# Layer norms, attention, routed LoRA, WKV mixing and a mixture of experts

A Trainium2 kernel in raw Bass, and a series of changes to it. Each change is traced through the code, then its result is given.

The kernel takes eight sequences through layer norm, attention, routed LoRA, WKV mixing and a mixture of experts. All engines walk one list of named pieces made by `opening` and `timeline`, and each engine runs the pieces that its own table holds. One `timeline(q, i, n)` overlaps three sequences: attention steps of `i` beside LoRA, WKV and gating of `q`, then 32 expert blocks of `q` beside the tail of `i` and the score maxima of `n`. TensorE fills eight PSUM banks, VectorE and ScalarE empty them, GpSimd computes the inverse roots and part of the bf16 splitting, and SyncE issues the DMAs. Semaphores whose targets `at(b, k, of)` grow with the sequence order the engines and dependent work within one engine, while each engine's queue issues its own pieces in order.

## The inputs

The reference program's inputs, by name, type and shape:

~~~text
L0_attn_x: float32 [8, 512, 128]
L0_attn_qkv_w: float32 [384, 128]
L0_attn_qkv_b: float32 [384]
L0_attn_out_w: float32 [128, 128]
L0_attn_out_b: float32 [128]
L0_ffn_base_w: float32 [128, 128]
L0_ffn_base_b: float32 [128]
L0_ffn_lora_A: float32 [128, 8]
L0_ffn_lora_B: float32 [8, 8, 128]
L0_ffn_router_w: float32 [8, 128]
L0_ffn_router_b: float32 [8]
L1_attn_time_decay: float32 [128]
L1_attn_time_mix_k: float32 [1, 1, 128]
L1_attn_time_mix_v: float32 [1, 1, 128]
L1_attn_time_mix_r: float32 [1, 1, 128]
L1_attn_Wk: float32 [128, 128]
L1_attn_Wv: float32 [128, 128]
L1_attn_Wr: float32 [128, 128]
L1_attn_Wo: float32 [128, 128]
L1_attn_ln_g: float32 [128]
L1_attn_ln_b: float32 [128]
L1_ffn_W_gate: float32 [128, 8]
L1_ffn_W1: float32 [8, 128, 512]
L1_ffn_b1: float32 [8, 512]
L1_ffn_W2: float32 [8, 512, 128]
L1_ffn_b2: float32 [8, 128]
~~~

## The kernel

This version passes the check below. Parts that the changes do not touch are left out, as marked.

~~~python
from contextlib import ExitStack
import numpy as np
import concourse.bass as bass
from concourse import mybir
F32 = mybir.dt.float32
BF16 = mybir.dt.bfloat16
ALU = mybir.AluOpType
ACT = mybir.ActivationFunctionType
AX = mybir.AxisListType
P = 128
BATCH, SEQ, D = 8, 512, 128
NT = SEQ // P
HEADS, DH = 16, 8
HG = 4
GROUPS = HEADS // HG
EXPERTS, HID = 8, 512
HB = HID // P
RANK, LORA_E = 8, 8
LORA_SCALE = 16.0 / RANK
EPS = 1e-5
WKV_EPS = 1e-8
SLOTS = [(0, 0), (0, 1), (1, 0), (1, 1), (0, 2), (2, 0)]
BIAS_ROW = DH * len(SLOTS)
MAX_ROW = BIAS_ROW + 3 * NT
CONST_ROWS = 3 * NT + 2
UNITS = HEADS * NT
LEAD = 16
STEPS = GROUPS * NT
BANK_MAX = (0, 1)
BANK_EXP = (2, 3)
BANK_OUT = 4
BANK_A, BANK_B, BANK_C = 5, 6, 7
EARLY_STEPS = 2
FILL = """lora_mm lora_stats - lora_norm_out lora_res - - wkv_norm - wkv_t
    wkv_mix1 wkv_k wkv_v wkv_den wkv_num wkv_gate wkv_inv - - wkv_out
    wkv_stats wkv_res moe_norm moe_t moe_gate moe_top moe_exp moe_share""".split()
LORA = "lora_t lora_route lora_logits lora_exp lora_outer lora_outer_t".split()
FINISH = ["moe_sum_t", "moe_sum_stats", "moe_res"]
UNITS_E = EXPERTS * HB
BESIDE = {2: (("head_norm3", "i"),), 3: (("heads_t", "i"),), 4: (("attn_mm", "i"),), 5: (("attn_stats", "i"),),
          7: (("attn_res", "i"),), 9: (("lora_norm", "i"),),
          **{11 + 2 * k: ((f, "i"),) for k, f in enumerate(LORA)}}
PREPARE = {12: ("pre_stats",), 15: ("pre_norm",), 19: ("pre_t",), 20: ("qk_mm",), 21: ("qk_scale",),
           22: ("v_mm", "qk_hi"), 24: ("qk_mid",), 26: ("store_parts",)}
ROWS_AT = {0: (0,), **{HB * e - 3: (e,) for e in range(1, EXPERTS)}}
LAST_FROM = 10
FIRST_MAX = 7
def timeline(q, i, n):
    seq = {"q": q, "i": i, "n": n}
    yield "loads", i, n
    started = UNITS_E - LAST_FROM - len(LORA) if i is None else 0
    slots = iter([[(f if k >= started else "-", q, None)] + [(p, n, None) for p in PREPARE.get(k, ())] for k, f in enumerate(FILL)])
    for s in range(EARLY_STEPS, STEPS):
        for h4 in range(HG):
            yield "score", i, (s, h4)
            if h4 % 2:
                yield from next(slots)
            if h4 == 1 and s % NT == 1 and s > NT:
                yield "head_t", i, s // NT - 1
        yield from step_end(i, s)
    yield "share_t", q, None
    yield "weigh", i, STEPS - 1
    yield "stacks", n, None
    yield "head_out", i, GROUPS - 1
    yield "v_bias", n, None
    u = 0
    for k in range(UNITS_E):
        yield "expert", q, k
        if k == 1:
            yield "head_t", i, GROUPS - 1
        if n is not None or k < LAST_FROM:
            for name, who in BESIDE.get(k, ()):
                yield name, seq[who], None
        else:
            yield (LORA + FILL)[k - LAST_FROM], i, None
        if k >= FIRST_MAX:
            left = HG * NT + LEAD - u
            for _ in range(min(left, 2 if left > UNITS_E - k else 1)):
                yield "score_max", n, u
                u += 1
                if u == HG * NT + LEAD // 2:
                    yield "max_t", n, 0
    yield "expert_sum", q, None
    finish = iter([(f, q, None) for f in FINISH])
    for s in range(EARLY_STEPS):
        for h4 in range(HG):
            yield "score", n, (s, h4)
            if h4 % 2 and (f := next(finish, None)):
                yield f
        yield from step_end(n, s)
def step_end(i, s):
    if s > 0:
        yield "weigh", i, s - 1
    if s % NT == 0 and s > 0:
        yield "head_out", i, s // NT - 1
    if s % NT == 1 and s > NT:
        yield "head_norm", i, s // NT - 1
    if s % NT == 2 and s // NT + 1 < GROUPS:
        yield "max_t", i, s // NT + 1
def opening():
    for name in ("first_load", "pre_stats", "pre_norm", "pre_t", "qk_mm", "qk_scale", "v_mm", "qk_hi", "v_bias", "qk_mid",
                 "store_parts", "stacks"):
        yield name, 0, None
    for u in range(HG * NT + LEAD):
        yield "score_max", 0, u
        if u + 1 == HG * NT + LEAD // 2:
            yield "max_t", 0, 0
    for s in range(EARLY_STEPS):
        for h4 in range(HG):
            yield "score", 0, (s, h4)
        yield from step_end(0, s)
    yield "tables", 0, None
def row_bank(b):
    return BANK_MAX[0] if isinstance(b, int) and b >= BATCH - 2 else BANK_C
def run_pieces(order, pieces):
    for name, seq, arg in order:
        if seq is not None and name in pieces:
            pieces[name](seq, arg) if arg is not None else pieces[name](seq)
def rounds(eng, pieces):
    run_pieces(opening(), pieces)
    run_pieces(timeline(None, 0, 1), pieces)
    with eng.Fori(0, BATCH - 2) as q:
        run_pieces(timeline(q, q + 1, q + 2), pieces)
    run_pieces(timeline(BATCH - 2, BATCH - 1, None), pieces)
    run_pieces(timeline(BATCH - 1, None, None), pieces)
def at(b, k, of):
    return b * of + k
def layer_norms_attention_lora_wkv_moe_kernel(nc, t):
    ctx = ExitStack()
    with ctx:
        def sb(name, shape, dt=F32):
            return ctx.enter_context(nc.sbuf_tensor(name, shape, dt))
        def sem(name):
            return ctx.enter_context(nc.semaphore(name))
        ps = ctx.enter_context(nc.psum_tensor("ps", [P, 8, SEQ], F32))
        def bank4(n, w=D):
            return ps[:, n, 0:NT * w].rearrange("p (t w) -> p t w", t=NT)
# ... lines 138 to 170 left out
        LN = ("a", "ao", "b", "bo", "c", "co", "d", "do")
# ... lines 172 to 224 left out
        share_rest = sb("share_rest", [P, NT, EXPERTS])
        share_parts = sb("share_parts", [P, NT, P], BF16)
        share_t = sb("share_t", [P, SEQ], BF16)
        share_row = sb("share_row", [P, 2, SEQ])
        hidden = sb("hidden", [P, 2, SEQ])
        b1_col = hidden[:].rearrange("p k n -> p (k n)")[:, 0:UNITS_E * 3 * EXPERTS].rearrange(
            "p (n c) -> p n c", c=3 * EXPERTS)
        moe_t = sb("moe_t", [P, SEQ])
        result = sb("result", [P, NT, D])
        names = [f"{a}_{n}" for n in LN for a in ("stats", "moments", "vareps", "rstd", "normed")]
        names += """loaded_pre loaded_attn loaded cleared_stacks pool_consts cleared consts_ready skip_mm x_skip_loaded skip_sum skip_hi skip_rest skip_done td_done
            x_loaded out_stored res_a res_b res_c res_d
            ht_a_mm ht_a qk_mm v_mm qk_scaled qk_hi qk_rest1 qk_mid qk_lo v_done parts_stored
            stacks_loaded s1_ready s1_used max_mm max_hi_s max_lo_s mrow0 mrow1
            s2_ready probs_done pv_done ov_done heads_t_s heads_mm inv_s heads_s heads_all_mm heads_all_s
            attn_mm attn_s
            ht_b_mm ht_b rm_mm logits_s rmax_s rshift_s rexp_s rsum_s rinv_s gating_s mid_s outer_s
            outer_mm outer_t_s lora_mm
            c_var1 c_vareps2 c_rstd2 xs_mm xs_s delta_s mix_s wkv_k_mm wkv_v_mm wkv_r_mm expk_s expr_s kv_s
            den_s num_s deneps_s denr_s winv_s wkv_s wkvo_mm
# ... lines 245 to 247 left out
        S = {n: sem(n) for n in names}
# ... lines 249 to 255 left out
        loads = [
            (wo[:], t["wo"]), (bo[:], t["bo"].partition_broadcast(P)),
            (w_rm[:, 0:LORA_E], t["route_w"]), (w_rm[:, LORA_E:], t["lora_a"]),
            (b_route[:], t["route_b"].partition_broadcast(P)), (w_base[:], t["base_w"]),
            (lora_b[0:LORA_E * RANK, :], t["lora_b"]), (lora_b[LORA_E * RANK:LORA_E * RANK + 1, :], t["base_b"]),
            (decay[:], t["decay"]), (ln_g[:], t["ln_g"]), (ln_b[:], t["ln_b"]),
            (mix_k[:], t["mix_k"]), (mix_v[:], t["mix_v"]), (mix_r[:], t["mix_r"]),
            (wkk[:], t["wkk"]), (wkv_[:], t["wkv"]), (wkr[:], t["wkr"]), (wko[:], t["wko"]),
            (w_gate[:], t["w_gate"]), (b1[:], t["b1"]),
            (b2x3[0:8, :], t["b2"]), (b2x3[8:16, :], t["b2"]), (b2x3[16:24, :], t["b2"]),
            (pick[:], t["pick"]),
            (w1[:], t["w1"].rearrange("e d h -> d e h")),
            (w2[:], t["w2"].rearrange("e (n p) d -> p (e n) d", p=P)),
        ]
        LOADED_PRE, LOADED_ATTN, LOADED = (16 * len(x) for x in (loads_pre, loads_attn, loads))
        SLOT_DMAS = 2 * len(SLOTS) + 1
        def unit(u):
            return u // (HG * NT), u // NT % HG + u // (HG * NT) * HG, u % NT
        @block.sync
        def _(sp):
            def fetch(dst, b, done):
                sp.dma_start(dst[:], t["x"][bass.ds(b, 1), :, :].rearrange("o (t p) d -> p (o t) d", p=P)
                             ).then_inc(S[done], 16)
            def loads_x(i, n=None):
                if i is not None:
                    if not isinstance(i, int) or i > 0:
                        sp.wait_ge(S["res_a"], at(i, 0, 1))
                    fetch(x_skip, i, "x_skip_loaded")
                if n is not None:
                    sp.wait_ge(S["normed_a"], at(n, 0, 1))
                    fetch(x_in, n, "x_loaded")
            def store_parts(b):
                for i, n in ((0, 1), (1, 2)):
                    sp.wait_ge(S["qk_lo"], at(b, n, 2))
                    sp.wait_ge(S["qk_mid"], at(b, n, 2))
                    sp.dma_start(t["parts"][i].rearrange("k p n -> p k n"), qk_parts[i][:]
                                 ).then_inc(S["parts_stored"], 16)
            def build_stacks(b):
                sp.wait_ge(S["parts_stored"], at(b, 1, 1) * 32)
                if not isinstance(b, int) or b > 0:
                    sp.wait_ge(S["pv_done"], at(b - 1, STEPS, STEPS))
                for s, pair in enumerate(SLOTS):
                    for i, stack in ((0, q_stack), (1, k_stack)):
                        sp.dma_start(stack[DH * s:DH * s + DH, :, :],
                                     t["parts"][i, pair[i]].rearrange("(h d) n -> d h n", d=DH)
                                     ).then_inc(S["stacks_loaded"], 16)
                sp.dma_start(q_stack[MAX_ROW:MAX_ROW + 2, :, :], t["q_rows"][3 * NT:3 * NT + 2]
                             ).then_inc(S["stacks_loaded"], 16)
            def max_rows(b, g):
                dst = q_stack[:, HG * g:HG * g + HG, :]
                sp.wait_ge(S["max_lo_s"], at(b, g + 1, GROUPS))
                for k, src in ((0, max_hi), (1, max_lo)):
                    sp.dma_start(dst[MAX_ROW + k:MAX_ROW + k + 1].rearrange("p h (i c) -> p (h i) c", c=P),
                                 src[:, g % 2, :]).then_inc(S[f"mrow{g % 2}"], 16)
            def store(b):
                sp.wait_ge(S["res_d"], at(b, 1, 1))
                sp.dma_start(t["out"][bass.ds(b, 1), :, :].rearrange("o (t p) d -> p (o t) d", p=P), result[:]
                             ).then_inc(S["out_stored"], 16)
            def first_loads(b):
                fetch(x_in, b, "x_loaded")
                for dst, src in loads_pre:
                    sp.dma_start(dst, src).then_inc(S["loaded_pre"], 16)
                sp.wait_ge(S["cleared_stacks"], 2)
                for dst, src in loads_attn:
                    sp.dma_start(dst, src).then_inc(S["loaded_attn"], 16)
                for dst, src in loads:
                    sp.dma_start(dst, src).then_inc(S["loaded"], 16)
            rounds(sp, {"first_load": first_loads, "loads": loads_x,
                        "store_parts": store_parts, "stacks": build_stacks, "max_t": max_rows, "moe_res": store})
            sp.wait_ge(S["out_stored"], 16 * (BATCH + 1))
        @block.gpsimd
        def _(pool):
            pool.memset(eps[:], EPS)
            pool.memset(minus_half[:], -0.5).then_inc(S["pool_consts"], 1)
            pool.memset(lora_b[:], 0.0)
            pool.memset(k_stack[:].bitcast(mybir.dt.uint32), 0).then_inc(S["cleared_stacks"], 1)
            pool.memset(v_aug[:], 0.0)
            pool.memset(share_parts[:], 0.0)
            pool.memset(outer[:], 0.0)
            pool.memset(skip_parts[:], 0.0)
            pool.memset(b1_col, 0.0)
            pool.memset(xs_t[:, 0:1], 0.0).then_inc(S["cleared"], 1)
            pool.wait_ge(S["pool_consts"], 1)
            def rsqrt(b, n):
                pool.wait_ge(S[f"moments_{n}"], at(b, 1, 1))
                pool.tensor_tensor(var_eps[n][:], moments[n][:, :, 1], eps[:], ALU.add
                                   ).then_inc(S[f"vareps_{n}"], 1)
                pool.wait_ge(S[f"vareps_{n}"], at(b, 1, 1))
                pool.tensor_tensor(rstd[n][:], var_eps[n][:], minus_half[:], ALU.pow
                                   ).then_inc(S[f"rstd_{n}"], 1)
            def rsqrt_twice(b):
                pool.wait_ge(S["rstd_c"], at(b, 1, 1))
                pool.tensor_tensor(var1[:], moments["c"][:, :, 1], rstd["c"][:], ALU.mult).then_inc(S["c_var1"], 1)
                pool.wait_ge(S["c_var1"], at(b, 1, 2))
                pool.tensor_tensor(var1[:], var1[:], rstd["c"][:], ALU.mult).then_inc(S["c_var1"], 1)
                pool.wait_ge(S["c_var1"], at(b, 2, 2))
                pool.tensor_tensor(var1[:], var1[:], eps[:], ALU.add).then_inc(S["c_vareps2"], 1)
                pool.wait_ge(S["c_vareps2"], at(b, 1, 1))
                pool.tensor_tensor(rstd2[:], var1[:], minus_half[:], ALU.pow).then_inc(S["c_rstd2"], 1)
                pool.wait_ge(S["c_rstd2"], at(b, 1, 2))
                pool.tensor_tensor(rstd12[:], rstd2[:], rstd["c"][:], ALU.mult).then_inc(S["c_rstd2"], 1)
            def split_rest(b):
                for i in range(2):
                    pool.wait_ge(S["qk_hi"], at(b, i + 1, 2))
                    pool.tensor_tensor(qk_rest[i][:], qk[i][:], qk_parts[i][:, 0, :], ALU.subtract
                                       ).then_inc(S["qk_rest1"], 1)
            def split_low(b):
                for i in range(2):
                    pool.wait_ge(S["qk_mid"], at(b, i + 1, 2))
                    pool.tensor_tensor(qk_parts[i][:, 2, :], qk_rest[i][:], qk_parts[i][:, 1, :], ALU.subtract
                                       ).then_inc(S["qk_lo"], 1)
            def lora_res(b):
                rsqrt(b, "c")
                rsqrt_twice(b)
            rounds(pool, {
                "pre_stats": lambda b: rsqrt(b, "a"), "qk_hi": split_rest, "qk_mid": split_low,
                "attn_stats": lambda b: rsqrt(b, "ao"), "attn_res": lambda b: rsqrt(b, "b"),
                "lora_stats": lambda b: rsqrt(b, "bo"), "lora_res": lora_res,
                "wkv_stats": lambda b: rsqrt(b, "co"), "wkv_res": lambda b: rsqrt(b, "d"),
                "moe_sum_stats": lambda b: rsqrt(b, "do")})
        @block.scalar
        def _(act):
            def transposed(b, n):
                act.wait_ge(S[f"ht_{n}_mm"], at(b, 1, 1))
                act.activation(h_t[n][:], ps[:, {"a": BANK_MAX[0], "b": BANK_B, "d": BANK_C}[n], :], ACT.Copy
                               ).then_inc(S[f"ht_{n}"], 1)
            def high(b):
                for i in range(2):
                    act.wait_ge(S["qk_scaled"], at(b, i + 1, 2))
                    act.activation(qk_parts[i][:, 0, :], qk[i][:], ACT.Copy).then_inc(S["qk_hi"], 1)
            def middle(b):
                for i in range(2):
                    act.wait_ge(S["qk_rest1"], at(b, i + 1, 2))
                    act.activation(qk_parts[i][:, 1, :], qk_rest[i][:], ACT.Copy).then_inc(S["qk_mid"], 1)
            def exps(b, where):
                s, h = where
                if s >= 2 and h == 0:
                    act.wait_ge(S["pv_done"], at(b, s - 1, STEPS))
                n = HG * s + h
                act.wait_ge(S["s2_ready"], at(b, n + 1, UNITS))
                act.activation(probs[:, s % 2, h, :], ps[:, BANK_EXP[n % 2], :], ACT.Exp
                               ).then_inc(S["probs_done"], 1)
            def head_out(b, g):
                act.wait_ge(S["pv_done"], at(b, NT * (g + 1), STEPS))
                act.activation(heads_t[:], ps[:, BANK_OUT, :], ACT.Copy).then_inc(S["heads_t_s"], 1)
            def heads_transposed(b):
                act.wait_ge(S["heads_all_mm"], at(b, 1, 1))
                act.activation(heads_all_t[:], ps[:, BANK_A, :], ACT.Copy).then_inc(S["heads_all_s"], 1)
            def route_exps(b):
                act.wait_ge(S["rshift_s"], at(b, 1, 1))
                act.activation(route_exp[:], shifted[:], ACT.Exp).then_inc(S["rexp_s"], 1)
            def outer_transposed(b):
                act.wait_ge(S["outer_mm"], at(b, 1, 1))
                act.activation(outer_t[:], ps[:, BANK_A, :], ACT.Copy).then_inc(S["outer_t_s"], 1)
            def wkv_transposed(b):
                act.wait_ge(S["xs_mm"], at(b, 1, 1))
                act.activation(xs_t[:, 1:], ps[:, BANK_B, :], ACT.Identity, bias=ln_b[:], scale=ln_g[:]
                               ).then_inc(S["xs_s"], 1)
            def exp_keys(b):
                act.wait_ge(S["wkv_k_mm"], at(b, 1, 1))
                act.activation(exp_k[:], ps[:, BANK_C, :], ACT.Exp).then_inc(S["expk_s"], 1)
            def exp_receptance(b):
                act.wait_ge(S["wkv_r_mm"], at(b, 1, 1))
                act.activation(exp_r[:], ps[:, BANK_C, :], ACT.Exp, scale=-1.0).then_inc(S["expr_s"], 1)
            def gate_exps(b):
                act.wait_ge(S["gshift_s"], at(b, 1, 1))
                act.activation(gate_exp[:], gate_sh[:], ACT.Exp).then_inc(S["gexp_s"], 1)
            def shares_transposed(b):
                act.wait_ge(S["share_mm"], at(b, 1, 1))
                act.activation(share_t[:], ps[:, BANK_B, :].bitcast(BF16)[:, 0:SEQ], ACT.Copy
                               ).then_inc(S["share_t_s"], 1)
            def share_rows(b, k):
                for e in ROWS_AT.get(k, ()):
                    act.wait_ge(S["row_mm"], at(b, e + 1, EXPERTS))
                    if e >= 2:
                        act.wait_ge(S["hidden_s"], at(b, HB * (e - 1), UNITS_E))
                    act.activation(share_row[:, e % 2, :], ps[:, row_bank(b), :], ACT.Copy).then_inc(S["row_s"], 1)
            def expert_sum(b):
                act.wait_ge(S["y_mm"], at(b, 1, 1))
                act.activation(moe_t[:], ps[:, BANK_OUT, :], ACT.Copy).then_inc(S["y_s"], 1)
            def tables(b):
                act.wait_ge(S["loaded"], LOADED)
                act.activation(td[:], decay[:], ACT.Exp).then_inc(S["td_done"], 1)
            rounds(act, {
# ... lines 440 to 447 left out
        def _(pe):
            def mm(out, lhs, rhs, start=True, stop=True, **kw):
                return pe.matmul(out, lhs, rhs, start=start, stop=stop, skip_group_check=True, **kw)
            def tables(b):
                pe.wait_ge(S["loaded"], LOADED)
                pe.wait_ge(S["consts_ready"], 1)
                for n in range(EXPERTS * HB):
                    last = mm(ps[0:3 * EXPERTS, BANK_B, 0:D], b1_col[:, n, :], w2[:, n, :],
                              start=(n == 0), stop=(n == EXPERTS * HB - 1))
                last.then_inc(S["skip_mm"], 1)
            def transposes(b, n, bank, done):
                if isinstance(b, int) and b == 0:
                    pe.wait_ge(S["loaded_pre"], LOADED_PRE)
                pe.wait_ge(S[f"normed_{n}"], at(b, 1, 1))
                for i in range(NT):
                    last = pe.transpose(ps[:, bank, i * P:(i + 1) * P], normed[n][:, i, :], ident[:])
                last.then_inc(S[done], 1)
            def project(b):
                pe.wait_ge(S["ht_a"], at(b, 1, 1))
                if not isinstance(b, int) or b > 0:
                    pe.wait_ge(S["max_lo_s"], at(b - 1, GROUPS, GROUPS))
                mm(ps[:, BANK_MAX[1], :], wq[:], h_t["a"][:]).then_inc(S["qk_mm"], 1)
                mm(ps[:, BANK_A, :], wk[:], h_t["a"][:]).then_inc(S["qk_mm"], 1)
            def project_values(b):
                pe.wait_ge(S["qk_scaled"], at(b, 2, 2))
                for i in range(NT):
                    last = mm(ps[:, BANK_MAX[0], i * D:(i + 1) * D], h_t["a"][:, i * P:(i + 1) * P], wv[:])
                last.then_inc(S["v_mm"], 1)
            def score_max(b, u):
                _, h, i = unit(u)
                bank = ps[:, BANK_MAX[u % 2], :]
                if u == 0:
                    if isinstance(b, int) and b == 0:
                        pe.wait_ge(S["loaded_attn"], LOADED_ATTN)
                    pe.wait_ge(S["stacks_loaded"], at(b, 1, 1) * 16 * SLOT_DMAS)
                    pe.wait_ge(S["v_done"], at(b, 1, 1))
                pe.wait_ge(S["s1_used"], at(b, u + 1, UNITS))
                mm(bank, q_stack[:, h, i * P:(i + 1) * P], k_stack[:, h, :], stop=False)
                mm(bank[:, i * P:(i + 1) * P], identb[:], diag[:, h, :], start=False
                   ).then_inc(S["s1_ready"], 1)
            def max_transpose(b, g):
                pe.wait_ge(S["s1_used"], at(b, 2 + (g + 1) * HG * NT, UNITS))
                if g == 0 and (not isinstance(b, int) or b > 0):
                    pe.wait_ge(S["outer_t_s"], at(b - 1, 1, 1))
                if g >= 2:
                    pe.wait_ge(S["heads_s"], at(b, g - 1, GROUPS))
                pe.transpose(ps[0:HG * NT, BANK_A, 0:P], maxima[:, g % 2, :], ident[:]).then_inc(S["max_mm"], 1)
            def score(b, where):
                s, h4 = where
                u = HG * NT + LEAD + HG * s + h4
                if u < UNITS:
                    score_max(b, u)
                g, j = s // NT, s % NT
                h, n = HG * g + h4, HG * s + h4
                if j == 0 and h4 == 0:
                    pe.wait_ge(S[f"mrow{g % 2}"], at(b, g // 2 + 1, GROUPS // 2) * 32)
                pe.wait_ge(S["probs_done"], at(b, n + 1, UNITS))
                bank = ps[:, BANK_EXP[n % 2], :]
                mm(bank, k_stack[:, h, j * P:(j + 1) * P], q_stack[:, h, :], stop=False)
                mm(bank[:, j * P:(j + 1) * P], identb[:], diag[:, h, :], start=False
                   ).then_inc(S["s2_ready"], 1)
            def weigh_values(b, s):
                g, j = s // NT, s % NT
                pe.wait_ge(S["probs_done"], at(b, 2 + HG * (s + 1), UNITS))
                if j == 0 and g > 0:
                    pe.wait_ge(S["heads_t_s"], at(b, g, GROUPS))
                for r in range(HG):
                    last = mm(ps[32 * r:32 * r + 32, BANK_OUT, :], v_aug[:, j, HG * g + r, :],
                              probs[:, s % 2, r, :], start=(j == 0), stop=(j == NT - 1), tile_position=(0, 32 * r))
                last.then_inc(S["pv_done"], 1)
# ... lines 518 to 526 left out
            def heads_all(b):
                pe.wait_ge(S["heads_s"], at(b, GROUPS, GROUPS))
                for i in range(NT):
                    last = pe.transpose(ps[:, BANK_A, i * P:(i + 1) * P],
                                        heads[:, i, :, :].rearrange("p h d -> p (h d)"), ident[:])
                last.then_inc(S["heads_all_mm"], 1)
            def project_out(b):
                pe.wait_ge(S["heads_all_s"], at(b, 1, 1))
                for i in range(NT):
                    last = mm(ps[:, BANK_A, i * D:(i + 1) * D], heads_all_t[:, i * P:(i + 1) * P], wo[:])
                last.then_inc(S["attn_mm"], 1)
            def route(b):
                pe.wait_ge(S["ht_b"], at(b, 1, 1))
                for i in range(NT):
                    last = mm(ps[:, BANK_A, i * 16:(i + 1) * 16], h_t["b"][:, i * P:(i + 1) * P], w_rm[:])
                last.then_inc(S["rm_mm"], 1)
            def outer_transpose(b):
                pe.wait_ge(S["outer_s"], at(b, 1, 1))
                for i in range(NT):
                    last = pe.transpose(ps[:, BANK_A, i * P:(i + 1) * P], outer[:, i, :], ident[:])
                last.then_inc(S["outer_mm"], 1)
            def lora_out(b):
                pe.wait_ge(S["outer_t_s"], at(b, 1, 1))
                for i in range(NT):
                    out = ps[:, BANK_B, i * D:(i + 1) * D]
                    mm(out, h_t["b"][:, i * P:(i + 1) * P], w_base[:], stop=False)
                    last = mm(out, outer_t[:, i * P:(i + 1) * P], lora_b[:], start=False)
                last.then_inc(S["lora_mm"], 1)
            def wkv_keys(b):
                pe.wait_ge(S["mix_s"], at(b, 1, 3))
                mm(ps[:, BANK_C, :], wkk[:], mixed[0][:]).then_inc(S["wkv_k_mm"], 1)
            def wkv_values(b):
                pe.wait_ge(S["mix_s"], at(b, 2, 3))
                mm(ps[:, BANK_B, :], wkv_[:], mixed[1][:]).then_inc(S["wkv_v_mm"], 1)
                pe.wait_ge(S["mix_s"], at(b, 3, 3))
                pe.wait_ge(S["expk_s"], at(b, 1, 1))
                mm(ps[:, BANK_C, :], wkr[:], mixed[2][:]).then_inc(S["wkv_r_mm"], 1)
            def wkv_out(b):
                pe.wait_ge(S["wkv_s"], at(b, 1, 1))
                for i in range(NT):
                    last = mm(ps[:, BANK_B, i * D:(i + 1) * D], wkv[:, i * P:(i + 1) * P], wko[:])
                last.then_inc(S["wkvo_mm"], 1)
            def gate(b):
                pe.wait_ge(S["ht_d"], at(b, 1, 1))
                for i in range(NT):
                    last = mm(ps[:, BANK_B, i * EXPERTS:(i + 1) * EXPERTS], h_t["d"][:, i * P:(i + 1) * P], w_gate[:])
                last.then_inc(S["gate_mm"], 1)
            def share_transpose(b):
                pe.wait_ge(S["slo_s"], at(b, 1, 1))
                pe.wait_ge(S["smid_s"], at(b, 1, 1))
                shares = ps[:, BANK_B, :].bitcast(BF16)
                for i in range(NT):
                    last = pe.transpose(shares[:, i * P:(i + 1) * P], share_parts[:, i, :], identb[:])
                last.then_inc(S["share_mm"], 1)
            def down(b, n):
                pe.wait_ge(S["hidden_s"], at(b, n + 1, UNITS_E))
                return mm(ps[:, BANK_OUT, :], w2[:, n, :], hidden[:, n % 2, :], start=False, stop=(n == UNITS_E - 1))
            def expert_block(b, n):
                for e in ROWS_AT.get(n, ()):
                    if e == 0:
                        pe.wait_ge(S["share_t_s"], at(b, 1, 1))
                    else:
                        pe.wait_ge(S["row_s"], at(b, e, EXPERTS))
                    mm(ps[:, row_bank(b), :], pick[:, e, :], share_t[:]).then_inc(S["row_mm"], 1)
                if n >= 2:
                    pe.wait_ge(S["hidden_s"], at(b, n - 1, UNITS_E))
                e, k = n // HB, n % HB
                mm(ps[:, BANK_EXP[n % 2], :], w1[:, e, k * P:(k + 1) * P], h_t["d"][:]).then_inc(S["z_mm"], 1)
                if n == 0:
                    if not isinstance(b, int) or b < BATCH - 1:
                        pe.wait_ge(S["heads_t_s"], at(b + 1, GROUPS, GROUPS))
                    for k in range(3):
                        mm(ps[:, BANK_OUT, :], skip_parts[:, k, :], share_t[:], start=(k == 0), stop=False)
                else:
                    down(b, n - 1)
            def expert_sum(b):
                down(b, UNITS_E - 1).then_inc(S["y_mm"], 1)
            def expert_sum_transpose(b):
                pe.wait_ge(S["y_s"], at(b, 1, 1))
                for i in range(NT):
                    last = pe.transpose(ps[:, BANK_A, i * P:(i + 1) * P], moe_t[:, i * P:(i + 1) * P], ident[:])
                last.then_inc(S["yt_mm"], 1)
# ... lines 609 to 620 left out
        def _(dve):
            dve.memset(q_stack[:].bitcast(mybir.dt.uint32), 0).then_inc(S["cleared_stacks"], 1)
            def tables(b):
                dve.wait_ge(S["loaded"], LOADED)
                dve.wait_ge(S["cleared"], 1)
                dve.memset(ones[:], 1.0)
# ... lines 627 to 636 left out
                R = 3 * EXPERTS
                dve.tensor_tensor(skip[:], ps[0:R, BANK_B, 0:D], b2x3[:], ALU.add).then_inc(S["skip_sum"], 1)
                dve.wait_ge(S["skip_sum"], 1)
                dve.tensor_copy(skip_parts[0:R, 0, :], skip[:]).then_inc(S["skip_hi"], 1)
# ... lines 641 to 651 left out
            def residual(b):
                return x_in if isinstance(b, int) and b == BATCH - 1 else x_res
            def norm_stats(b, n, src):
                for i in range(NT):
                    last = dve.bn_stats(stats[n][:, i, :], src[:, i, :])
                last.then_inc(S[f"stats_{n}"], 1)
                dve.wait_ge(S["loaded_pre"], LOADED_PRE)
                dve.wait_ge(S[f"stats_{n}"], at(b, 1, 1))
                for i in range(NT):
                    last = dve.bn_aggr(moments[n][:, i, :], stats[n][:, i, :])
                last.then_inc(S[f"moments_{n}"], 1)
            def normalize(b, n, src, scale=None, ready=None):
                if ready is None:
                    scale = rstd[n]
# ... lines 666 to 672 left out
            def add_residual(b, n, base, out, done):
                dve.wait_ge(S[f"normed_{n}"], at(b, 1, 1))
                dve.tensor_tensor(out[:], base[:], normed[n][:], ALU.add).then_inc(S[done], 1)
                dve.wait_ge(S[done], at(b, 1, 1))
            def scale_qk(b):
                dve.wait_ge(S["qk_mm"], at(b, 1, 2))
                dve.tensor_scalar(qk[0][:], ps[:, BANK_MAX[1], :], bq[:], float(DH) ** -0.5, ALU.add, ALU.mult
                                  ).then_inc(S["qk_scaled"], 1)
                dve.wait_ge(S["qk_mm"], at(b, 2, 2))
                dve.tensor_scalar(qk[1][:], ps[:, BANK_A, :], bk[:], None, ALU.add).then_inc(S["qk_scaled"], 1)
            def bias_values(b):
                if isinstance(b, int) and b == 0:
# ... lines 685 to 694 left out
            def row_max(b, u):
                g = u // (HG * NT)
                dve.wait_ge(S["s1_ready"], at(b, u + 1, UNITS))
                dve.tensor_reduce(maxima[:, g % 2, u % (HG * NT):u % (HG * NT) + 1], ps[:, BANK_MAX[u % 2], :],
                                  AX.X, ALU.max).then_inc(S["s1_used"], 1)
            def max_parts(b, g):
                src = ps[0:HG * NT, BANK_A, 0:P]
                dve.wait_ge(S["max_mm"], at(b, g + 1, GROUPS))
                if g >= 2:
                    dve.wait_ge(S[f"mrow{g % 2}"], at(b, g // 2, GROUPS // 2) * 32)
                dve.tensor_scalar(max_hi[:, g % 2, :], src, -1.0, None, ALU.mult).then_inc(S["max_hi_s"], 1)
                dve.wait_ge(S["max_hi_s"], at(b, g + 1, GROUPS))
                dve.scalar_tensor_tensor(max_lo[:, g % 2, :], src, -1.0, max_hi[:, g % 2, :], ALU.mult, ALU.subtract
                                         ).then_inc(S["max_lo_s"], 1)
            def head_norm(b, g):
                cols = bank4(BANK_A).rearrange("p t (h c) -> p t h c", c=32)
                dve.wait_ge(S["heads_mm"], at(b, g + 1, GROUPS))
                dve.reciprocal(inv_sum[:], cols[:, :, :, DH]).then_inc(S["inv_s"], 1)
                dve.wait_ge(S["inv_s"], at(b, g + 1, GROUPS))
                dve.tensor_tensor(heads[:, :, HG * g:HG * g + HG, :], cols[:, :, :, 0:DH],
                                  inv_sum[:].unsqueeze(3).to_broadcast([P, NT, HG, DH]), ALU.mult
                                  ).then_inc(S["heads_s"], 1)
            def step_max(b, where):
                s, h4 = where
                u = HG * NT + LEAD + HG * s + h4
                if u < UNITS:
                    row_max(b, u)
            def attn_stats(b):
                dve.wait_ge(S["attn_mm"], at(b, 1, 1))
                for i in range(NT):
                    last = dve.tensor_tensor(attn[:, i, :], ps[:, BANK_A, i * D:(i + 1) * D], bo[:], ALU.add)
                last.then_inc(S["attn_s"], 1)
                dve.wait_ge(S["attn_s"], at(b, 1, 1))
                norm_stats(b, "ao", attn)
            def attn_res(b):
                normalize(b, "ao", attn)
                dve.wait_ge(S["x_skip_loaded"], at(b, 1, 1) * 16)
                add_residual(b, "ao", x_skip, x_attn, "res_a")
                norm_stats(b, "b", x_attn)
# ... lines 734 to 745 left out
            def route_outer(b):
# ... lines 747 to 755 left out
                dve.tensor_tensor(products, gating[:].unsqueeze(3).to_broadcast([P, NT, LORA_E, RANK]),
                                  mid[:].unsqueeze(2).to_broadcast([P, NT, LORA_E, RANK]), ALU.mult
                                  ).then_inc(S["outer_s"], 1)
            def lora_stats(b):
                dve.wait_ge(S["lora_mm"], at(b, 1, 1))
                norm_stats(b, "bo", bank4(BANK_B))
            def lora_res(b):
                add_residual(b, "bo", x_attn, residual(b), "res_b")
                norm_stats(b, "c", residual(b))
            last_x, x = xs_t[:, 0:SEQ], xs_t[:, 1:]
            def wkv_mix(b):
                dve.wait_ge(S["xs_s"], at(b, 1, 1))
                dve.tensor_tensor(delta[:], x, last_x, ALU.subtract).then_inc(S["delta_s"], 1)
                dve.wait_ge(S["delta_s"], at(b, 1, 1))
                mix(0, mix_k)
            def mix(i, m):
                    dve.scalar_tensor_tensor(mixed[i][:], delta[:], m[:], last_x, ALU.mult, ALU.add
                                             ).then_inc(S["mix_s"], 1)
            def wkv_mix2(b):
                mix(1, mix_v)
                mix(2, mix_r)
            def wkv_den(b):
                dve.wait_ge(S["expk_s"], at(b, 1, 1))
                dve.wait_ge(S["wkv_v_mm"], at(b, 1, 1))
                dve.tensor_tensor_scan(den[:], td_row[:], exp_k[:], 0.0, ALU.mult, ALU.add).then_inc(S["den_s"], 1)
                dve.tensor_tensor(kv[:], ps[:, BANK_B, :], exp_k[:], ALU.mult).then_inc(S["kv_s"], 1)
            def wkv_num(b):
                dve.wait_ge(S["kv_s"], at(b, 1, 1))
                dve.tensor_tensor_scan(num[:], td_row[:], kv[:], 0.0, ALU.mult, ALU.add).then_inc(S["num_s"], 1)
                dve.wait_ge(S["den_s"], at(b, 1, 1))
                dve.tensor_scalar(den_eps[:], den[:], WKV_EPS, None, ALU.add).then_inc(S["deneps_s"], 1)
            def wkv_gate(b):
                dve.wait_ge(S["expr_s"], at(b, 1, 1))
                dve.wait_ge(S["deneps_s"], at(b, 1, 1))
                dve.scalar_tensor_tensor(den[:], exp_r[:], 1.0, den_eps[:], ALU.add, ALU.mult).then_inc(S["denr_s"], 1)
            def wkv_inverse(b):
                dve.wait_ge(S["denr_s"], at(b, 1, 1))
                dve.reciprocal(den_eps[:], den[:]).then_inc(S["winv_s"], 1)
                dve.wait_ge(S["winv_s"], at(b, 1, 1))
                dve.wait_ge(S["num_s"], at(b, 1, 1))
                dve.tensor_tensor(wkv[:], num[:], den_eps[:], ALU.mult).then_inc(S["wkv_s"], 1)
            def wkv_stats(b):
                dve.wait_ge(S["wkvo_mm"], at(b, 1, 1))
                norm_stats(b, "co", bank4(BANK_B))
            def wkv_res(b):
                normalize(b, "co", bank4(BANK_B))
                add_residual(b, "co", residual(b), residual(b), "res_c")
                norm_stats(b, "d", residual(b))
            wide = [P, NT, EXPERTS]
            def gate_top(b):
                dve.wait_ge(S["gate_mm"], at(b, 1, 1))
                dve.tensor_copy(gates[:], ps[:, BANK_B, 0:NT * EXPERTS].rearrange("p (t e) -> p t e", t=NT)
                                ).then_inc(S["gates_s"], 1)
                dve.wait_ge(S["loaded_pre"], LOADED_PRE)
                dve.wait_ge(S["gates_s"], at(b, 1, 1))
                for i in range(NT):
# ... lines 812 to 818 left out
            def gate_share(b):
# ... lines 820 to 831 left out
                part = [share_parts[:, :, k * EXPERTS:(k + 1) * EXPERTS] for k in range(3)]
                dve.tensor_copy(part[0], share[:]).then_inc(S["shi_s"], 1)
                dve.wait_ge(S["shi_s"], at(b, 1, 1))
                dve.tensor_tensor(share_rest[:], share[:], part[0], ALU.subtract).then_inc(S["srest_s"], 1)
                dve.wait_ge(S["srest_s"], at(b, 1, 1))
                dve.tensor_copy(part[1], share_rest[:]).then_inc(S["smid_s"], 1)
                dve.wait_ge(S["smid_s"], at(b, 1, 1))
                dve.tensor_tensor(part[2], share_rest[:], part[1], ALU.subtract).then_inc(S["slo_s"], 1)
            def hidden_block(b, n):
                e = n // HB
                dve.wait_ge(S["z_mm"], at(b, n + 1, UNITS_E))
                dve.wait_ge(S["row_s"], at(b, e + 1, EXPERTS))
                dve.scalar_tensor_tensor(hidden[:, n % 2, :], ps[:, BANK_EXP[n % 2], :], neg_b1[:, n:n + 1],
                                         share_row[:, e % 2, :], ALU.max, ALU.mult).then_inc(S["hidden_s"], 1)
            def moe_stats(b):
                dve.wait_ge(S["yt_mm"], at(b, 1, 1))
                norm_stats(b, "do", bank4(BANK_A))
            def moe_res(b):
                normalize(b, "do", bank4(BANK_A))
                dve.wait_ge(S["out_stored"], at(b, 1, 1) * 16)
                add_residual(b, "do", residual(b), result, "res_d")
            def pre_stats(b):
                dve.wait_ge(S["x_loaded"], at(b, 1, 1) * 16)
                norm_stats(b, "a", x_in)
# ... lines 856 to 868 left out
_OUT = (BATCH, SEQ, D)
def shape_constants():
    def bits(v):
        return (np.ascontiguousarray(v, dtype=np.float32).view(np.uint32) >> 16).astype(np.uint16)
# ... lines 873 to 893 left out
def kernel(**inputs):
# ... lines 895 to 920 left out
    t = {k: nc.dram_tensor(f"in_{k}", v.shape, mybir.dt.from_np(v.dtype), kind="ExternalInput").ap()
         for k, v in arrays.items()}
    t.update({k: t[k].bitcast(BF16) for k in ("identb", "diag", "q_rows", "k_rows", "pick")})
    t["out"] = nc.dram_tensor("out", _OUT, F32, kind="ExternalOutput").ap()
    t["parts"] = nc.dram_tensor("qk_parts_dram", (2, 3, P, SEQ), BF16, kind="Internal").ap()
# ... lines 926 to 929 left out
~~~

## The check

Each version is built for the chip and then run in the instruction-level simulator with its race detector on. The run must end, and the outputs must be finite and agree with the reference within bounds. A version can fail by a data race (a PSUM bank conflict among them), a semaphore race, a deadlock, NaN or inf, wrong values, a read of memory that it has not written, or a refusal by the build. The simulator fills memory that was never written with NaN and refuses most reads of bytes that still belong to an earlier tile.

## Change 1, to the kernel above

~~~diff
--- before.py
+++ after.py
@@ -24,7 +24,6 @@
 MAX_ROW = BIAS_ROW + 3 * NT
 CONST_ROWS = 3 * NT + 2
 UNITS = HEADS * NT
-LEAD = 16
 STEPS = GROUPS * NT
 BANK_MAX = (0, 1)
 BANK_EXP = (2, 3)
@@ -45,6 +44,9 @@
 ROWS_AT = {0: (0,), **{HB * e - 3: (e,) for e in range(1, EXPERTS)}}
 LAST_FROM = 10
 FIRST_MAX = 7
+MAX_IN_STEP = (0, 0, 4, 4, 4, 4, 4, 4, 4, 4)
+UNITS_BEFORE = UNITS - sum(MAX_IN_STEP)
+FIRST_GROUP_AT = 22
 def timeline(q, i, n):
     seq = {"q": q, "i": i, "n": n}
     yield "loads", i, n
@@ -74,12 +76,12 @@
         else:
             yield (LORA + FILL)[k - LAST_FROM], i, None
         if k >= FIRST_MAX:
-            left = HG * NT + LEAD - u
+            left = UNITS_BEFORE - u
             for _ in range(min(left, 2 if left > UNITS_E - k else 1)):
                 yield "score_max", n, u
                 u += 1
-                if u == HG * NT + LEAD // 2:
-                    yield "max_t", n, 0
+            if k == FIRST_GROUP_AT:
+                yield "max_t", n, 0
     yield "expert_sum", q, None
     finish = iter([(f, q, None) for f in FINISH])
     for s in range(EARLY_STEPS):
@@ -97,13 +99,17 @@
         yield "head_norm", i, s // NT - 1
     if s % NT == 2 and s // NT + 1 < GROUPS:
         yield "max_t", i, s // NT + 1
+def max_units(s, h4):
+    if s >= len(MAX_IN_STEP) or h4 >= MAX_IN_STEP[s]:
+        return ()
+    return (UNITS_BEFORE + sum(MAX_IN_STEP[:s]) + h4,)
 def opening():
     for name in ("first_load", "pre_stats", "pre_norm", "pre_t", "qk_mm", "qk_scale", "v_mm", "qk_hi", "v_bias", "qk_mid",
                  "store_parts", "stacks"):
         yield name, 0, None
-    for u in range(HG * NT + LEAD):
+    for u in range(UNITS_BEFORE):
         yield "score_max", 0, u
-        if u + 1 == HG * NT + LEAD // 2:
+        if u + 1 == HG * NT + 4:
             yield "max_t", 0, 0
     for s in range(EARLY_STEPS):
         for h4 in range(HG):
@@ -494,8 +500,7 @@
                 pe.transpose(ps[0:HG * NT, BANK_A, 0:P], maxima[:, g % 2, :], ident[:]).then_inc(S["max_mm"], 1)
             def score(b, where):
                 s, h4 = where
-                u = HG * NT + LEAD + HG * s + h4
-                if u < UNITS:
+                for u in max_units(s, h4):
                     score_max(b, u)
                 g, j = s // NT, s % NT
                 h, n = HG * g + h4, HG * s + h4
@@ -716,8 +721,7 @@
                                   ).then_inc(S["heads_s"], 1)
             def step_max(b, where):
                 s, h4 = where
-                u = HG * NT + LEAD + HG * s + h4
-                if u < UNITS:
+                for u in max_units(s, h4):
                     row_max(b, u)
             def attn_stats(b):
                 dve.wait_ge(S["attn_mm"], at(b, 1, 1))
~~~

The change spreads the later score_max units over steps by MAX_IN_STEP and, in timeline, yields the first max_t after expert block k == FIRST_GROUP_AT, 22. Two things are to be checked: whether score_max and row_max finish each group's units before the s1_used wait in its max_transpose, and whether outer_transpose precedes, in PE order, the max_transpose that awaits outer_t_s.

`max_transpose` asks `s1_used` for 2 + 16(g + 1) per sequence, the 2 being the two free banks that `score_max` also counts. Blocks 7 to 13 issue 14 units and blocks 14 to 22 nine more, so 23 stand ahead of group 0 in `timeline` and 20 in `opening`, against 16. Steps 2 to 9 issue four each, giving 36, 52 and 64 after steps 2, 6 and 10 against 32, 48 and 64. On VectorE each `row_max` precedes the matching `max_parts`. Before group 1 overwrites `BANK_A`, `score_max(35)` has waited for unit 33, whose `row_max` follows `moe_res`, the bank's earlier reader. The units of step 9 are reduced ahead of `pre_norm` in slot 15, whose `normed_a` the `pre_t` piece awaits before it overwrites `BANK_MAX[0]`.

`lora_outer_t` is at block 21 of `BESIDE` and `max_t` follows the units of block 22. TensorE thus issues `outer_transpose(i)` first, and `outer_transposed(i)` raises `outer_t_s` to the `at(n - 1, 1, 1)` awaited. The Trainium skill's page on PSUM has matmuls complete in program order, so `outer_mm` follows the whole transpose. For `b` of 0 the test `b > 0` skips this wait. Neither wait looks behind itself.

Verdict: it passes the check.

Result: the version passed the check.

## Change 2, on top of change 1

~~~diff
--- before.py
+++ after.py
@@ -30,28 +30,26 @@
 BANK_OUT = 4
 BANK_A, BANK_B, BANK_C = 5, 6, 7
 EARLY_STEPS = 2
-FILL = """lora_mm lora_stats - lora_norm_out lora_res - - wkv_norm - wkv_t
+FILL = """lora_mm lora_stats lora_norm_out - lora_res - - wkv_norm - wkv_t
     wkv_mix1 wkv_k wkv_v wkv_den wkv_num wkv_gate wkv_inv - - wkv_out
     wkv_stats wkv_res moe_norm moe_t moe_gate moe_top moe_exp moe_share""".split()
 LORA = "lora_t lora_route lora_logits lora_exp lora_outer lora_outer_t".split()
 FINISH = ["moe_sum_t", "moe_sum_stats", "moe_res"]
 UNITS_E = EXPERTS * HB
-BESIDE = {2: (("head_norm3", "i"),), 3: (("heads_t", "i"),), 4: (("attn_mm", "i"),), 5: (("attn_stats", "i"),),
-          7: (("attn_res", "i"),), 9: (("lora_norm", "i"),),
-          **{11 + 2 * k: ((f, "i"),) for k, f in enumerate(LORA)}}
+BESIDE = {2: ("head_norm3",), 3: ("heads_t",), 4: ("attn_mm",), 5: ("attn_stats",), 7: ("attn_res",),
+          9: ("lora_norm",), **{11 + 2 * k: (f,) for k, f in enumerate(LORA)}}
 PREPARE = {12: ("pre_stats",), 15: ("pre_norm",), 19: ("pre_t",), 20: ("qk_mm",), 21: ("qk_scale",),
            22: ("v_mm", "qk_hi"), 24: ("qk_mid",), 26: ("store_parts",)}
 ROWS_AT = {0: (0,), **{HB * e - 3: (e,) for e in range(1, EXPERTS)}}
-LAST_FROM = 10
+LAST_BESIDE = dict(enumerate((names.split("+") for names in """- - head_norm3 heads_t attn_mm attn_stats - attn_res - lora_norm lora_t lora_route lora_logits lora_exp lora_outer+lora_outer_t lora_mm lora_stats - lora_norm_out lora_res - wkv_norm wkv_t wkv_mix1 wkv_k wkv_v wkv_den wkv_num wkv_gate+wkv_inv wkv_out wkv_stats wkv_res+moe_norm+moe_t+moe_gate+moe_top+moe_exp+moe_share""".split())))
 FIRST_MAX = 7
-MAX_IN_STEP = (0, 0, 4, 4, 4, 4, 4, 4, 4, 4)
+MAX_IN_STEP = (1, 1, 4, 4, 4, 4, 4, 4, 3, 3)
 UNITS_BEFORE = UNITS - sum(MAX_IN_STEP)
 FIRST_GROUP_AT = 22
 def timeline(q, i, n):
-    seq = {"q": q, "i": i, "n": n}
     yield "loads", i, n
-    started = UNITS_E - LAST_FROM - len(LORA) if i is None else 0
-    slots = iter([[(f if k >= started else "-", q, None)] + [(p, n, None) for p in PREPARE.get(k, ())] for k, f in enumerate(FILL)])
+    slots = iter([[(f, q if i is not None else None, None)] + [(p, n, None) for p in PREPARE.get(k, ())]
+                  for k, f in enumerate(FILL)])
     for s in range(EARLY_STEPS, STEPS):
         for h4 in range(HG):
             yield "score", i, (s, h4)
@@ -70,11 +68,8 @@
         yield "expert", q, k
         if k == 1:
             yield "head_t", i, GROUPS - 1
-        if n is not None or k < LAST_FROM:
-            for name, who in BESIDE.get(k, ()):
-                yield name, seq[who], None
-        else:
-            yield (LORA + FILL)[k - LAST_FROM], i, None
+        for name in BESIDE.get(k, ()) if n is not None else LAST_BESIDE[k]:
+            yield name, i, None
         if k >= FIRST_MAX:
             left = UNITS_BEFORE - u
             for _ in range(min(left, 2 if left > UNITS_E - k else 1)):
@@ -237,6 +232,8 @@
             "p (n c) -> p n c", c=3 * EXPERTS)
         moe_t = sb("moe_t", [P, SEQ])
         result = sb("result", [P, NT, D])
+        def normed_t(b, n):
+            return h_t["a" if n == "d" and isinstance(b, int) and b == BATCH - 1 else n]
         names = [f"{a}_{n}" for n in LN for a in ("stats", "moments", "vareps", "rstd", "normed")]
         names += """loaded_pre loaded_attn loaded cleared_stacks pool_consts cleared consts_ready skip_mm x_skip_loaded skip_sum skip_hi skip_rest skip_done td_done
             x_loaded out_stored res_a res_b res_c res_d
@@ -383,7 +380,7 @@
         def _(act):
             def transposed(b, n):
                 act.wait_ge(S[f"ht_{n}_mm"], at(b, 1, 1))
-                act.activation(h_t[n][:], ps[:, {"a": BANK_MAX[0], "b": BANK_B, "d": BANK_C}[n], :], ACT.Copy
+                act.activation(normed_t(b, n)[:], ps[:, {"a": BANK_MAX[0], "b": BANK_B, "d": BANK_C}[n], :], ACT.Copy
                                ).then_inc(S[f"ht_{n}"], 1)
             def high(b):
                 for i in range(2):
@@ -574,7 +571,7 @@
             def gate(b):
                 pe.wait_ge(S["ht_d"], at(b, 1, 1))
                 for i in range(NT):
-                    last = mm(ps[:, BANK_B, i * EXPERTS:(i + 1) * EXPERTS], h_t["d"][:, i * P:(i + 1) * P], w_gate[:])
+                    last = mm(ps[:, BANK_B, i * EXPERTS:(i + 1) * EXPERTS], normed_t(b, "d")[:, i * P:(i + 1) * P], w_gate[:])
                 last.then_inc(S["gate_mm"], 1)
             def share_transpose(b):
                 pe.wait_ge(S["slo_s"], at(b, 1, 1))
@@ -596,7 +593,7 @@
                 if n >= 2:
                     pe.wait_ge(S["hidden_s"], at(b, n - 1, UNITS_E))
                 e, k = n // HB, n % HB
-                mm(ps[:, BANK_EXP[n % 2], :], w1[:, e, k * P:(k + 1) * P], h_t["d"][:]).then_inc(S["z_mm"], 1)
+                mm(ps[:, BANK_EXP[n % 2], :], w1[:, e, k * P:(k + 1) * P], normed_t(b, "d")[:]).then_inc(S["z_mm"], 1)
                 if n == 0:
                     if not isinstance(b, int) or b < BATCH - 1:
                         pe.wait_ge(S["heads_t_s"], at(b + 1, GROUPS, GROUPS))
~~~

The change gives the last sequence its own schedule, LAST_BESIDE, moves lora_norm_out one slot earlier, reshapes MAX_IN_STEP, and puts that sequence's transposed "d" input in h_t["a"] through normed_t. Two things are to be checked: whether h_t["a"] has no remaining reader when transposed overwrites it, and whether LAST_BESIDE runs every piece once without disturbing buffers or banks that the experts of BATCH - 2 still use.

For `"d"`, `normed_t` returns `h_t["a"]` only with the integer 7. Its readers for sequence 7 are `project` and `project_values`, in `PREPARE` slots 20 and 22 of the loop's last trip. `transposed(7, "d")` waits for `ht_d_mm` of 8, raised by transposes queued later on TensorE, where matmuls complete in order, so both reads are over. `gate` and `expert_block` receive the same integer 7 and read the same buffer.

`LAST_BESIDE` has 32 entries and names every piece of `LORA` and `FILL` once, producers first. With `i` None, `slots` carries None for `FILL`, so nothing of sequence 7 runs twice. Experts of 6 use `BANK_EXP`, `BANK_OUT` and, through `row_bank(6)`, `BANK_MAX[0]`; the listed pieces use `BANK_A`, `BANK_B` and `BANK_C`. `residual(7)` is `x_in`, which leaves `x_res` to `moe_res(6)`, and `share_t` is rewritten only by the next timeline's piece.

`lora_norm_out` still follows `lora_stats`. `MAX_IN_STEP` sums to 32, with 38, 54 and 64 units ahead of the later group transposes against 32, 48 and 64. Each wait and buffer holds.

Verdict: it passes the check.

Result: the version passed the check.

## Change 3, on top of change 2

~~~diff
--- before.py
+++ after.py
@@ -41,7 +41,10 @@
 PREPARE = {12: ("pre_stats",), 15: ("pre_norm",), 19: ("pre_t",), 20: ("qk_mm",), 21: ("qk_scale",),
            22: ("v_mm", "qk_hi"), 24: ("qk_mid",), 26: ("store_parts",)}
 ROWS_AT = {0: (0,), **{HB * e - 3: (e,) for e in range(1, EXPERTS)}}
-LAST_BESIDE = dict(enumerate((names.split("+") for names in """- - head_norm3 heads_t attn_mm attn_stats - attn_res - lora_norm lora_t lora_route lora_logits lora_exp lora_outer+lora_outer_t lora_mm lora_stats - lora_norm_out lora_res - wkv_norm wkv_t wkv_mix1 wkv_k wkv_v wkv_den wkv_num wkv_gate+wkv_inv wkv_out wkv_stats wkv_res+moe_norm+moe_t+moe_gate+moe_top+moe_exp+moe_share""".split())))
+LAST_BESIDE = dict(enumerate((names.split("+") for names in """- - head_norm3 heads_t attn_mm attn_stats attn_res lora_norm
+    lora_t lora_route lora_logits lora_exp+lora_outer lora_outer_t lora_mm lora_stats lora_norm_out+lora_res
+    - wkv_norm wkv_t wkv_mix1 wkv_k wkv_v wkv_den wkv_num wkv_gate+wkv_inv wkv_out wkv_stats wkv_res
+    moe_norm moe_t moe_gate+moe_top moe_exp+moe_share""".split())))
 FIRST_MAX = 7
 MAX_IN_STEP = (1, 1, 4, 4, 4, 4, 4, 4, 3, 3)
 UNITS_BEFORE = UNITS - sum(MAX_IN_STEP)
@@ -571,7 +574,7 @@
             def gate(b):
                 pe.wait_ge(S["ht_d"], at(b, 1, 1))
                 for i in range(NT):
-                    last = mm(ps[:, BANK_B, i * EXPERTS:(i + 1) * EXPERTS], normed_t(b, "d")[:, i * P:(i + 1) * P], w_gate[:])
+                    last = mm(ps[:, BANK_B, i * EXPERTS:(i + 1) * EXPERTS], h_t["d"][:, i * P:(i + 1) * P], w_gate[:])
                 last.then_inc(S["gate_mm"], 1)
             def share_transpose(b):
                 pe.wait_ge(S["slo_s"], at(b, 1, 1))
@@ -593,7 +596,7 @@
                 if n >= 2:
                     pe.wait_ge(S["hidden_s"], at(b, n - 1, UNITS_E))
                 e, k = n // HB, n % HB
-                mm(ps[:, BANK_EXP[n % 2], :], w1[:, e, k * P:(k + 1) * P], normed_t(b, "d")[:]).then_inc(S["z_mm"], 1)
+                mm(ps[:, BANK_EXP[n % 2], :], w1[:, e, k * P:(k + 1) * P], h_t["d"][:]).then_inc(S["z_mm"], 1)
                 if n == 0:
                     if not isinstance(b, int) or b < BATCH - 1:
                         pe.wait_ge(S["heads_t_s"], at(b + 1, GROUPS, GROUPS))
~~~

The change redistributes the pieces of LAST_BESIDE and makes gate and expert_block read h_t["d"] directly, while transposed still writes through normed_t. Two things are to be checked: whether LAST_BESIDE keeps each producer ahead of its consumers on every engine, and whether gate and expert_block read, for every b including BATCH - 1, the buffer that transposed wrote for that sequence.

`LAST_BESIDE` has 8 + 8 + 12 + 4 = 32 entries. `lora_outer` at block 11 precedes `lora_outer_t` at 12 and `lora_mm` at 13; `wkv_res` at 27 precedes `moe_norm` at 28, `moe_t` at 29, `moe_gate` at 30 and `moe_share` at 31. All engines walk the same list, so producers stay ahead of consumers.

`transposed(b, "d")` writes `normed_t(b, "d")`, which is `h_t["d"]` for sequences 0 to 6 and `h_t["a"]` for the integer 7. It then raises `ht_d` to 8. `gate(7)` waits for 8, passes, and reads `h_t["d"]`, whose last writer was `transposed(6, "d")` in the step phase of `timeline(6, 7, None)`. In the last timeline all 32 calls of `expert_block(7, n)` read the same old buffer.

Sequence 7 therefore gets its gates, shares and `w1` products from sequence 6's normalized tokens. The mixture output is that of sequence 6, added by `moe_res(7)` to the residual of sequence 7. Every semaphore is satisfied and nothing rewrites `h_t["d"]` meanwhile, so no wait or race stops it: the last of the eight outputs is simply wrong.

Verdict: it gives wrong values.

Result: the version gave wrong values.

~~~text
output 0 (8, 512, 128): relative error 2.066e-01 (under 2e-2 is asked for); farthest at (7, 405, 11): 3.9420526027679443 for -1.9964072704315186
~~~

## Change 4, on top of change 2

~~~diff
--- before.py
+++ after.py
@@ -380,7 +380,7 @@
         def _(act):
             def transposed(b, n):
                 act.wait_ge(S[f"ht_{n}_mm"], at(b, 1, 1))
-                act.activation(normed_t(b, n)[:], ps[:, {"a": BANK_MAX[0], "b": BANK_B, "d": BANK_C}[n], :], ACT.Copy
+                act.activation(h_t[n][:], ps[:, {"a": BANK_MAX[0], "b": BANK_B, "d": BANK_C}[n], :], ACT.Copy
                                ).then_inc(S[f"ht_{n}"], 1)
             def high(b):
                 for i in range(2):
@@ -409,7 +409,7 @@
                 act.activation(route_exp[:], shifted[:], ACT.Exp).then_inc(S["rexp_s"], 1)
             def outer_transposed(b):
                 act.wait_ge(S["outer_mm"], at(b, 1, 1))
-                act.activation(outer_t[:], ps[:, BANK_A, :], ACT.Copy).then_inc(S["outer_t_s"], 1)
+                act.activation(outer_t[:], ps[:, BANK_C, :], ACT.Copy).then_inc(S["outer_t_s"], 1)
             def wkv_transposed(b):
                 act.wait_ge(S["xs_mm"], at(b, 1, 1))
                 act.activation(xs_t[:, 1:], ps[:, BANK_B, :], ACT.Identity, bias=ln_b[:], scale=ln_g[:]
~~~

The change makes transposed write h_t[n] directly, while gate and expert_block still read through normed_t, and makes outer_transposed read BANK_C. Two things are to be checked: whether transposed, gate and expert_block use the same buffer for every b including BATCH - 1, and whether outer_transposed copies the bank that outer_transpose filled before it incremented outer_mm.

`transposed` now writes `h_t["d"]` for every `b`, while `gate` and `expert_block` read `normed_t(b, "d")`. For sequences 0 to 6 these are one buffer. For the integer 7 the readers take `h_t["a"]`, still holding the attention input of sequence 7, so that sequence would come out wrong. This fault is first met in block 31 of `timeline(BATCH - 2, BATCH - 1, None)`, almost at the end.

`outer_transpose` writes its four transposes to `ps[:, BANK_A, ...]` and raises `outer_mm`; `outer_transposed` waits for that and then copies `ps[:, BANK_C, :]`. `BANK_C` is filled by `wkv_keys`, `wkv_values`, the row matmul of `expert_block` and the transpose behind `ht_d`, all pieces of `FILL` or `expert`. In `timeline(None, 0, 1)` these carry None and are skipped, but `BESIDE` yields `lora_outer_t` for sequence 0 at block 21.

`outer_transposed(0)` thus reads a bank of `ps` that nothing has written, long before the other fault. On a chip the harm remains: by the Trainium skill's page on PSUM the bank holds zeros or what an earlier kernel left, and `outer_t` would not be the transposed `outer`.

Verdict: it reads memory that it has not written, or goes out of bounds.

Result: the version read memory that it had not written, or went out of bounds.

~~~text
RuntimeError: Attempt to read data for psum tensor ps (id: 1) accessed memory that's uninitialized
~~~
